# Gate broadcast for both expert layers split into four chunks with a semaphore each, and semaphore name lists trimmed per layer

A Trainium2 kernel in raw Bass, reviewed for correctness before it was run.

## The reference

~~~python
import numpy as np
import jax
import jax.numpy as jnp
def _softmax(x, axis=-1):
    return jax.nn.softmax(x, axis=axis)
def _gelu(x):
    return jax.nn.gelu(x, approximate=True)
def _silu(x):
    return jax.nn.silu(x)
def _sigmoid(x):
    return jax.nn.sigmoid(x)
def _layernorm(x, axis=-1, eps=1e-05):
    m = jnp.mean(x, axis=axis, keepdims=True)
    v = jnp.var(x, axis=axis, keepdims=True)
    return (x - m) / jnp.sqrt(v + eps)
def _scatter_add(tgt, idx, src, axis=0):
    return tgt.at[idx].add(src)
def _segment_sum(src, seg, n):
    return jax.ops.segment_sum(src, seg, n)
kernel_name = 'mk_flamingo_gated_d2_seqx_r8_1c8099'
def setup_inputs(seed: int=0):
    np.random.seed(seed)
    _w = jnp.asarray
    def _rec_inputs():
        import jax
        import jax.numpy as jnp
        _rk = jax.random.key(seed)
        x = -0.0002928 + 1 * jax.random.normal(jax.random.fold_in(_rk, 1), (8, 128, 128), jnp.float32)
        _lenS = 128 - jax.random.randint(jax.random.fold_in(_rk, 7), (8,), 0, max(1, 128 // 4) + 1, jnp.int32)
        _lenS2 = 128 - jax.random.randint(jax.random.fold_in(_rk, 8), (8,), 0, max(1, 128 // 4) + 1, jnp.int32)
        _ctx_1024P = jax.random.normal(jax.random.fold_in(_rk, 11), (8, 16, 128), jnp.float32)
        _ctx_1024c = jax.random.dirichlet(jax.random.fold_in(_rk, 511), 0.3 * jnp.ones((16,), jnp.float32), (8, 128))
        _ctx_1024t = jnp.einsum('bsk,bkd->bsd', _ctx_1024c, _ctx_1024P)
        _ctx_1024t = _ctx_1024t * jax.lax.rsqrt(jnp.mean(jnp.square(_ctx_1024t)) + 1e-12) * 0.953939
        ctx_1024 = -1.39393e-06 + 0.999914 * (_ctx_1024t + 0.3 * jax.random.normal(jax.random.fold_in(_rk, 611), (8, 128, 128), jnp.float32))
        _validS = jnp.arange(128)[None, :] < _lenS[:, None]
        _validS2 = jnp.arange(128)[None, :] < _lenS2[:, None]
        _causal = jnp.tril(jnp.ones((128, 128), dtype=bool))
        mask_BxS2_bf0 = jnp.logical_not(jnp.ones((8, 128), dtype=bool))
        _g = jax.random.normal(jax.random.fold_in(_rk, 9001), (2, 2), jnp.float32)
        _g = jnp.sign(_g) * jnp.maximum(jnp.abs(_g), 1.0) + (_g == 0) * 1.0
        g_xattn = _g[0]
        g_ffn = _g[1]
        return (x, ctx_1024, mask_BxS2_bf0, g_xattn, g_ffn)
    x, ctx_1024, mask_BxS2_bf0, g_xattn, g_ffn = _rec_inputs()
    def _L0_xattn_setup():
        import jax, jax.numpy as jnp
        import numpy as np
        DIM = 128
        HEADS = 16
        DIM_HEAD = 64
        INNER = HEADS * DIM_HEAD
        B, N = (2, 256)
        SCALE = DIM_HEAD ** (-0.5)
        key = jax.random.key(seed)
        ks = jax.random.split(key, 9)
        s_in = 1.0 / np.sqrt(DIM)
        s_inner = 1.0 / np.sqrt(INNER)
        return {'q': jax.random.normal(ks[0], (B, N, DIM), jnp.float32), 'k': jax.random.normal(ks[1], (B, N, DIM), jnp.float32), 'v': jax.random.normal(ks[2], (B, N, DIM), jnp.float32), 'Wq': jax.random.normal(ks[3], (DIM, INNER), jnp.float32) * s_in, 'Wk': jax.random.normal(ks[4], (DIM, INNER), jnp.float32) * s_in, 'Wv': jax.random.normal(ks[5], (DIM, INNER), jnp.float32) * s_in, 'Wo': jax.random.normal(ks[6], (INNER, DIM), jnp.float32) * s_inner, 'bo': jax.random.normal(ks[7], (DIM,), jnp.float32) * s_inner, 'mask': jnp.zeros((B, N), dtype=bool)}
    _L0_xattn_all = _L0_xattn_setup()
    _L0_xattn_in = {k: v for k, v in _L0_xattn_all.items() if k in ('Wq', 'Wk', 'Wv', 'Wo', 'bo')}
    del _L0_xattn_all
    def _L0_ffn_setup():
        import jax, jax.numpy as jnp
        import numpy as np
        B, S, D = (2, 256, 128)
        DFF = 256
        E_FFN = 8
        E_ZERO = 4
        E_TOT = E_FFN + E_ZERO
        TOP_K = 2
        key = jax.random.key(seed)
        k1, k2, k3, k4 = jax.random.split(key, 4)
        x = jax.random.normal(k1, (B, S, D), dtype=jnp.float32)
        gate_w = jax.random.normal(k2, (E_TOT, D), dtype=jnp.float32) * (1.0 / np.sqrt(D))
        expert_bias = jnp.zeros((E_TOT,), dtype=jnp.float32)
        w1 = jax.random.normal(k3, (E_FFN, DFF, D), dtype=jnp.float32) * (1.0 / np.sqrt(D))
        w2 = jax.random.normal(k4, (E_FFN, D, DFF), dtype=jnp.float32) * (1.0 / np.sqrt(DFF))
        return {'x': x, 'gate_w': gate_w, 'expert_bias': expert_bias, 'w1': w1, 'w2': w2}
    _L0_ffn_all = _L0_ffn_setup()
    _L0_ffn_in = {k: v for k, v in _L0_ffn_all.items() if k in ('gate_w', 'expert_bias', 'w1', 'w2')}
    del _L0_ffn_all
    def _L1_xattn_setup():
        import jax, jax.numpy as jnp
        import numpy as np
        D_MODEL = 128
        NUM_HEADS = 16
        D_HEAD = D_MODEL // NUM_HEADS
        B, LQ, LK = (4, 256, 256)
        key = jax.random.key(seed)
        ks = jax.random.split(key, 11)
        s = 1.0 / np.sqrt(D_MODEL)
        return {'query': jax.random.normal(ks[0], (B, LQ, D_MODEL), jnp.float32), 'key': jax.random.normal(ks[1], (B, LK, D_MODEL), jnp.float32), 'value': jax.random.normal(ks[2], (B, LK, D_MODEL), jnp.float32), 'Wq': jax.random.normal(ks[3], (D_MODEL, D_MODEL), jnp.float32) * s, 'bq': jax.random.normal(ks[4], (D_MODEL,), jnp.float32) * s, 'Wk': jax.random.normal(ks[5], (D_MODEL, D_MODEL), jnp.float32) * s, 'bk': jax.random.normal(ks[6], (D_MODEL,), jnp.float32) * s, 'Wv': jax.random.normal(ks[7], (D_MODEL, D_MODEL), jnp.float32) * s, 'bv': jax.random.normal(ks[8], (D_MODEL,), jnp.float32) * s, 'Wo': jax.random.normal(ks[9], (D_MODEL, D_MODEL), jnp.float32) * s, 'bo': jax.random.normal(ks[10], (D_MODEL,), jnp.float32) * s}
    _L1_xattn_all = _L1_xattn_setup()
    _L1_xattn_in = {k: v for k, v in _L1_xattn_all.items() if k in ('Wq', 'bq', 'Wk', 'bk', 'Wv', 'bv', 'Wo', 'bo')}
    del _L1_xattn_all
    def _L1_ffn_setup():
        import jax, jax.numpy as jnp
        import numpy as np
        BEST_K = 2
        def _expert(xf, w1, w3, w2):
            return jax.nn.silu(xf @ w1) * (xf @ w3) @ w2
        key = jax.random.key(seed)
        ks = jax.random.split(key, 9)
        E, S_sh, D, H = (8, 2, 128, 64)
        B, S = (2, 256)
        w = lambda k, shape: jax.random.normal(k, shape, dtype=jnp.float32) * 0.02
        return {'x': jax.random.normal(ks[0], (B, S, D), dtype=jnp.float32), 'router_w': w(ks[1], (D, E)), 'router_b': jnp.zeros((E,), dtype=jnp.float32), 'routed_w1': w(ks[2], (E, D, H)), 'routed_w3': w(ks[3], (E, D, H)), 'routed_w2': w(ks[4], (E, H, D)), 'shared_w1': w(ks[5], (S_sh, D, H)), 'shared_w3': w(ks[6], (S_sh, D, H)), 'shared_w2': w(ks[7], (S_sh, H, D))}
    _L1_ffn_all = _L1_ffn_setup()
    _L1_ffn_in = {k: v for k, v in _L1_ffn_all.items() if k in ('router_w', 'router_b', 'routed_w1', 'routed_w3', 'routed_w2', 'shared_w1', 'shared_w3', 'shared_w2')}
    del _L1_ffn_all
    return {'x': x, 'ctx_1024': ctx_1024, 'mask_BxS2_bf0': mask_BxS2_bf0, 'g_xattn': g_xattn, 'g_ffn': g_ffn, 'L0_xattn_Wq': _L0_xattn_in['Wq'], 'L0_xattn_Wk': _L0_xattn_in['Wk'], 'L0_xattn_Wv': _L0_xattn_in['Wv'], 'L0_xattn_Wo': _L0_xattn_in['Wo'], 'L0_xattn_bo': _L0_xattn_in['bo'], 'L0_ffn_gate_w': _L0_ffn_in['gate_w'], 'L0_ffn_expert_bias': _L0_ffn_in['expert_bias'], 'L0_ffn_w1': _L0_ffn_in['w1'], 'L0_ffn_w2': _L0_ffn_in['w2'], 'L1_xattn_Wq': _L1_xattn_in['Wq'], 'L1_xattn_bq': _L1_xattn_in['bq'], 'L1_xattn_Wk': _L1_xattn_in['Wk'], 'L1_xattn_bk': _L1_xattn_in['bk'], 'L1_xattn_Wv': _L1_xattn_in['Wv'], 'L1_xattn_bv': _L1_xattn_in['bv'], 'L1_xattn_Wo': _L1_xattn_in['Wo'], 'L1_xattn_bo': _L1_xattn_in['bo'], 'L1_ffn_router_w': _L1_ffn_in['router_w'], 'L1_ffn_router_b': _L1_ffn_in['router_b'], 'L1_ffn_routed_w1': _L1_ffn_in['routed_w1'], 'L1_ffn_routed_w3': _L1_ffn_in['routed_w3'], 'L1_ffn_routed_w2': _L1_ffn_in['routed_w2'], 'L1_ffn_shared_w1': _L1_ffn_in['shared_w1'], 'L1_ffn_shared_w3': _L1_ffn_in['shared_w3'], 'L1_ffn_shared_w2': _L1_ffn_in['shared_w2']}
def reference(x, ctx_1024, mask_BxS2_bf0, g_xattn, g_ffn, L0_xattn_Wq, L0_xattn_Wk, L0_xattn_Wv, L0_xattn_Wo, L0_xattn_bo, L0_ffn_gate_w, L0_ffn_expert_bias, L0_ffn_w1, L0_ffn_w2, L1_xattn_Wq, L1_xattn_bq, L1_xattn_Wk, L1_xattn_bk, L1_xattn_Wv, L1_xattn_bv, L1_xattn_Wo, L1_xattn_bo, L1_ffn_router_w, L1_ffn_router_b, L1_ffn_routed_w1, L1_ffn_routed_w3, L1_ffn_routed_w2, L1_ffn_shared_w1, L1_ffn_shared_w3, L1_ffn_shared_w2):
    import jax
    import jax.numpy as jnp
    def _L0_xattn_ref(q, k, v, Wq, Wk, Wv, Wo, bo, mask):
        import jax, jax.numpy as jnp
        import numpy as np
        DIM = 128
        HEADS = 16
        DIM_HEAD = 64
        INNER = HEADS * DIM_HEAD
        B, N = (2, 256)
        SCALE = DIM_HEAD ** (-0.5)
        b, n, _ = q.shape
        h, d = (HEADS, DIM_HEAD)
        def split_heads(x):
            return x.reshape(b, n, h, d).transpose(0, 2, 1, 3)
        qh = split_heads(q @ Wq)
        kh = split_heads(k @ Wk)
        vh = split_heads(v @ Wv)
        dots = jnp.einsum('bhid,bhjd->bhij', qh, kh) * SCALE
        mask_value = -jnp.finfo(dots.dtype).max
        dots = jnp.where(mask[:, None, None, :], mask_value, dots)
        causal = jnp.triu(jnp.ones((n, n), dtype=bool), k=1)
        dots = jnp.where(causal[None, None, :, :], mask_value, dots)
        attn = jax.nn.softmax(dots, axis=-1)
        out = jnp.einsum('bhij,bhjd->bhid', attn, vh)
        out = out.transpose(0, 2, 1, 3).reshape(b, n, h * d)
        return out @ Wo + bo
    def _L0_ffn_ref(x, gate_w, expert_bias, w1, w2):
        import jax, jax.numpy as jnp
        import numpy as np
        B, S, D = (2, 256, 128)
        DFF = 256
        E_FFN = 8
        E_ZERO = 4
        E_TOT = E_FFN + E_ZERO
        TOP_K = 2
        logits = jnp.einsum('btd,ed->bte', x, gate_w) + expert_bias
        topk_logits, topk_idx = jax.lax.top_k(logits, TOP_K)
        topk_w = jax.nn.softmax(topk_logits, axis=-1)
        onehot = jax.nn.one_hot(topk_idx, E_TOT, dtype=x.dtype)
        w = jnp.einsum('btk,btke->bte', topk_w, onehot)
        w_ffn = w[..., :E_FFN]
        w_zero = jnp.sum(w[..., E_FFN:], axis=-1)
        h = jax.nn.silu(jnp.einsum('btd,efd->btef', x, w1))
        y = jnp.einsum('btef,edf->bted', h, w2)
        out = jnp.einsum('bte,bted->btd', w_ffn, y) + w_zero[..., None] * x
        return out
    def _L1_xattn_ref(query, key, value, Wq, bq, Wk, bk, Wv, bv, Wo, bo):
        import jax, jax.numpy as jnp
        import numpy as np
        D_MODEL = 128
        NUM_HEADS = 16
        D_HEAD = D_MODEL // NUM_HEADS
        B, LQ, LK = (4, 256, 256)
        b = query.shape[0]
        q = (query @ Wq.T + bq).reshape(b, -1, NUM_HEADS, D_HEAD)
        k = (key @ Wk.T + bk).reshape(b, -1, NUM_HEADS, D_HEAD)
        v = (value @ Wv.T + bv).reshape(b, -1, NUM_HEADS, D_HEAD)
        scale = 1.0 / np.sqrt(D_HEAD).astype(np.float32)
        attn = jnp.einsum('bqhd,bkhd->bhqk', q, k) * scale
        attn = jax.nn.softmax(attn, axis=-1)
        out = jnp.einsum('bhqk,bkhd->bqhd', attn, v).reshape(b, -1, D_MODEL)
        return out @ Wo.T + bo
    def _L1_ffn_ref(x, router_w, router_b, routed_w1, routed_w3, routed_w2, shared_w1, shared_w3, shared_w2):
        import jax, jax.numpy as jnp
        import numpy as np
        BEST_K = 2
        def _expert(xf, w1, w3, w2):
            return jax.nn.silu(xf @ w1) * (xf @ w3) @ w2
        B, S, D = x.shape
        T = B * S
        xf = x.reshape(T, D)
        logits = xf @ router_w + router_b
        topk_vals, topk_idx = jax.lax.top_k(logits, BEST_K)
        sparse = jnp.full_like(logits, -jnp.inf)
        sparse = sparse.at[jnp.arange(T)[:, None], topk_idx].set(topk_vals)
        gates = jax.nn.softmax(sparse, axis=-1)
        routed = jax.vmap(_expert, in_axes=(None, 0, 0, 0))(xf, routed_w1, routed_w3, routed_w2)
        routed_out = jnp.einsum('etd,te->td', routed, gates)
        shared_out = jax.vmap(_expert, in_axes=(None, 0, 0, 0))(xf, shared_w1, shared_w3, shared_w2).sum(axis=0)
        return (routed_out + shared_out).reshape(B, S, D)
    x = x + jnp.tanh(g_xattn[0]) * _L0_xattn_ref(_layernorm(x, axis=-1), ctx_1024, ctx_1024, L0_xattn_Wq, L0_xattn_Wk, L0_xattn_Wv, L0_xattn_Wo, L0_xattn_bo, mask_BxS2_bf0)
    x = x + jnp.tanh(g_ffn[0]) * _L0_ffn_ref(_layernorm(x, axis=-1), L0_ffn_gate_w, L0_ffn_expert_bias, L0_ffn_w1, L0_ffn_w2)
    x = x + jnp.tanh(g_xattn[1]) * _L1_xattn_ref(_layernorm(x, axis=-1), ctx_1024, ctx_1024, L1_xattn_Wq, L1_xattn_bq, L1_xattn_Wk, L1_xattn_bk, L1_xattn_Wv, L1_xattn_bv, L1_xattn_Wo, L1_xattn_bo)
    x = x + jnp.tanh(g_ffn[1]) * _L1_ffn_ref(_layernorm(x, axis=-1), L1_ffn_router_w, L1_ffn_router_b, L1_ffn_routed_w1, L1_ffn_routed_w3, L1_ffn_routed_w2, L1_ffn_shared_w1, L1_ffn_shared_w3, L1_ffn_shared_w2)
    return x
_drawn_inputs = setup_inputs
def setup_inputs(seed=0):
    import zlib
    import numpy as np
    out = dict(_drawn_inputs(seed))
    spreads = {'g_ffn': (-1.0, 0.6), 'L0_ffn_expert_bias': (0.0, 0.1), 'L1_ffn_router_b': (0.0, 0.8)}
    factors = {'L1_xattn_bq': 2.918,
     'L1_xattn_bk': 8.0,
     'L1_ffn_router_w': 8.0,
     'L1_ffn_routed_w1': 8.0,
     'L1_ffn_routed_w3': 8.0,
     'L1_ffn_routed_w2': 8.0,
     'L1_ffn_shared_w1': 8.0,
     'L1_ffn_shared_w3': 8.0,
     'L1_ffn_shared_w2': 8.0}
    for name, (base, spread) in spreads.items():
        noise = np.random.default_rng([zlib.crc32(name.encode()), seed]).standard_normal(out[name].shape)
        drawn = base * np.exp(spread * noise) if base else spread * noise
        out[name] = jnp.asarray(drawn.astype(out[name].dtype))
    for name, factor in factors.items():
        out[name] = (out[name] * factor).astype(out[name].dtype)
    return out
~~~

## The kernel before

This version passed the check below.

Parts that the change does not touch are left out, as marked.

~~~python
import math
from contextlib import ExitStack
import concourse.bass as bass
from concourse import mybir
F32 = mybir.dt.float32
F32R = mybir.dt.float32r
BF16 = mybir.dt.bfloat16
U8 = mybir.dt.uint8
ALU = mybir.AluOpType
ACT = mybir.ActivationFunctionType
X = mybir.AxisListType.X
P = 128
B = 8
T = B * P
HALF = T // 2
HB = B // 2
H4 = 4
G = 4
DH0 = 64
SCALE0 = DH0 ** -0.5
DH1 = 8
SCALE1 = DH1 ** -0.5
GR = H4 * DH1
# ... lines 24 to 28 left out
MASKED = -float(2 ** 100)
EPS = 1e-5
N0 = 6
N1 = 2
def build(nc, x, ctxT, mask, g_x, g_f, w0, wo0, bo0, gw0, gb0, f0w1, f0w2,
          wqk1, bqk1, wv1, bv1, wo1, bo1, gw1, gb1, f1w13, f1w2,
          ident, causal, head_row, rev0, rev1, out):
    with ExitStack() as ctx:
        def sb(name, shape, dt=F32):
            return ctx.enter_context(nc.sbuf_tensor(name, shape, dt))
        def sem(name):
            return ctx.enter_context(nc.semaphore(name))
# ... lines 41 to 101 left out
        gbc = [sb(f"gbc{h}", [P, E0F, HALF]) for h in range(2)]
        hid = sb("hid", [P, 2, C0, HALF])
        y_g = sb("y_g", [P, 2, HALF])
        ew_hi = sb("ew_hi", [P, 2 * E0F * P], F32R)
        ew_lo = sb("ew_lo", [P, 2 * E0F * P], F32R)
        ew_raw = gbc[1][:].rearrange("p e t -> p (e t)")
        ew2 = sb("ew2", [P, E0F, C0, P])
        gate_dram = nc.dram_tensor("gate_dram", (4, E0, HALF), F32, kind="Internal").ap()
        bank = [ctx.enter_context(nc.psum_tensor(f"bank{i}", [P, 512], F32)) for i in range(8)]
        S_BANK, T_BANK, M_BANK, O_BANK, L_BANK = bank[0:2], bank[2:4], bank[4:6], bank[6], bank[7]
        def heads(b):
            return b[:, :].rearrange("p (h k) -> p h k", h=H4)
        def half(h):
            return slice(HALF * h, HALF * (h + 1))
        def seqs(h):
            return slice(HB * h, HB * (h + 1))
        def part_of_weights(n, part):
            if part == "v":
                return slice(512, 768), at[0]["wv_split"]
            return slice(0, 512 if n == 0 else 256), at[n]["w_split"]
        TILES1 = 2 * G * HB
        K_LO, Q_LO = slice(GR, 2 * GR), slice(2 * GR, 4 * GR)
        def by_seq(ap):
            return ap[:].rearrange("p (b k) -> p b k", b=HB)
        def bank1(r, j):
            return O_BANK if r < 2 else M_BANK[j]
        def pair1(u):
            return u if u < C1 else (u - 1) % C1
        def added(u):
            return u - u // E0F
        in_x, in_ctx, in_w, in_mask, in_misc, in_f0, in_w1, in_f1 = (
            sem(n) for n in ("in_x", "in_ctx", "in_w", "in_mask", "in_misc", "in_f0", "in_w1", "in_f1"))
        consts, ctx_hi, ctx_split, mask_done, tanh_done = (
            sem(n) for n in ("consts", "ctx_hi", "ctx_split", "mask_done", "tanh_done"))
        order = {e: [sem(f"{e}_order"), 0] for e in ("dve", "pool")}
        def link(eng, name, ins):
            c = order[name]
            c[1] += 1
            ins.then_inc(c[0], 1)
            eng.wait_ge(c[0], c[1])
        def named(prefix, names):
            return {n: sem(f"{prefix}_{n}") for n in names.split()}
        ln = [named(f"n{n}", "accT_t xz res stat rstd xn xnT_p xnT_hi xnT") for n in range(4)]
        at = [named(f"a{n}", "k_p q_p v_sb v_zero probsT_a w_in w_split wv_split wo_in b_in b_split proj q_ready k_ready v_p v_ready "
                    "scores nmax exp rsum probs_n probsT_p probsT o_p oT y_p acc "
                    "q_free k_free q_hi k_hi k_s") for n in range(2)]
        ex = [named(f"f{n}", "w_in w_hi w_lo wo_in h_p hid up y_p y_g acc "
                    "logit_p diff ediff gate gateT_p gateT gate_out gbc") for n in range(2)]
        fin_t, fin, stored = sem("fin_t"), sem("fin"), sem("stored")
        block = ctx.enter_context(nc.Block())
        @block.sync
        def _(sp):
            def spread(dst, src, n, s):
                sp.dma_start(dst, src.rearrange("(a t) -> a t", a=1).to_broadcast([P, n])).then_inc(s, 16)
            sp.dma_start(x_sb[:, seqs(0), :], x.rearrange("b t d -> t b d")[:, seqs(0), :]).then_inc(in_x, 16)
            sp.dma_start(ctx_f[:, half(0)], ctxT[:, half(0)]).then_inc(in_ctx, 16)
            sp.dma_start(w_raw[:], w0[0]).then_inc(at[0]["w_in"], 16)
            sp.dma_start(id_sb[:], ident).then_inc(in_w, 16)
            spread(mask_u8[:], mask, T, in_mask)
            sp.dma_start(causal_sb[:], causal).then_inc(in_mask, 16)
            sp.wait_ge(in_ctx, 16)
            sp.dma_start(ctx_f[:, half(1)], ctxT[:, half(1)]).then_inc(in_ctx, 16)
            for dst, src in ((col[:, 0:1], bo0), (col[:, 1:2], bo1), (col[:, 2:6], head_row)):
                sp.dma_start(dst, src).then_inc(in_misc, 16)
            spread(gates_in[:, 0:2], g_x, 2, in_misc)
            spread(gates_in[:, 2:4], g_f, 2, in_misc)
            sp.dma_start(x_sb[:, seqs(1), :], x.rearrange("b t d -> t b d")[:, seqs(1), :]).then_inc(in_f0, 16)
            sp.dma_start(gw_sb[0][:], gw0).then_inc(in_f0, 16)
            spread(gb_sb[0][:], gb0, E0, in_f0)
            spread(rev_sb[0][:], rev0, E0, in_f0)
            def row(src, i):
                return src[i] if isinstance(i, int) else src[bass.ds(i, 1)].rearrange("a p n -> (a p) n")
            def attention_weights(n, w_src, width, wo_src, wo_dst, b_src=None):
                a = at[n]
                def step(s, i, ahead):
                    if ahead is not None:
                        sp.wait_ge(a["w_split"], 2 * s + 2)
                        if n == 0:
                            sp.wait_ge(a["wv_split"], 2 * s + 2)
                        sp.dma_start(w_raw[:, 0:width], row(w_src, ahead)).then_inc(a["w_in"], 16)
                        if b_src is not None:
                            sp.wait_ge(a["b_split"], s + 1)
                            sp.dma_start(b_raw[:], row(b_src, ahead)).then_inc(a["b_in"], 16)
                    if not (isinstance(s, int) and s == 0):
                        sp.wait_ge(a["y_p"], s)
                    sp.dma_start(wo_dst, row(wo_src, i)).then_inc(a["wo_in"], 16)
                step(0, 0, 1)
                with sp.Fori(1, G - 1) as i:
                    step(i, i, i + 1)
                step(G - 1, G - 1, 0)
# ... lines 192 to 194 left out
            def expert_weights(n, w_src, w2_src):
                f, steps, width = ex[n], w_src.shape[0], w2_src.shape[2]
                if n:
                    sp.wait_ge(ex[0]["y_g"], 2 * E0F)
                sp.dma_start(ew_raw[:, 0:2 * P * steps].rearrange("p (e n) -> p e n", e=steps),
                             w_src.rearrange("e p n -> p e n")).then_inc(f["w_in"], 16)
                if n:
                    sp.wait_ge(ex[0]["y_p"], 2 * E0F)
                sp.dma_start(ew2[:, 0:steps].rearrange("p e c n -> p e (c n)")[:, :, 0:width],
                             w2_src.rearrange("e p n -> p e n")).then_inc(f["wo_in"], 16)
            def group_weights1(r):
                a = at[1]
                if r:
                    sp.wait_ge(a["w_split"], 2 * r)
                sp.dma_start(w_raw[:, 0:256], wqk1[r % G]).then_inc(a["w_in"], 16)
                if r:
                    sp.wait_ge(a["b_split"], r)
                sp.dma_start(b_raw[:], bqk1[r % G]).then_inc(a["b_in"], 16)
            expert_weights(0, f0w1, f0w2)
            attention_weights(0, w0, 768, wo0, wo_st[:].rearrange("p c n -> p (c n)"))
# ... lines 215 to 218 left out
            spread(rev_sb[1][:], rev1, E1, in_f1)
            sp.wait_ge(at[0]["w_split"], 4 * G)
            sp.wait_ge(at[0]["wv_split"], 4 * G)
            for r in range(3):
                group_weights1(r)
            expert_weights(1, f1w13, f1w2)
            for s in range(2 * G):
                if s + 3 < 2 * G:
                    group_weights1(s + 3)
                if s:
                    sp.wait_ge(at[1]["y_p"], s)
                sp.dma_start(wo1_st[0:GR, :], wo1[s % G]).then_inc(at[1]["wo_in"], 16)
            for h in range(2):
                sp.wait_ge(fin, h + 1)
                sp.dma_start(out.rearrange("b t d -> t b d")[:, seqs(h), :], xn[:, seqs(h), :]).then_inc(stored, 16)
            sp.wait_ge(stored, 32)
        @block.gpsimd
        def _(pool):
# ... lines 237 to 240 left out
            def split_experts(n, piece):
                f, w = ex[n], (E0F if n == 0 else C1) * 2 * P // 4
                sl = slice(w * piece, w * (piece + 1))
                pool.wait_ge(f["w_hi"], piece + 1)
                g.tensor_tensor(ew_lo[:, sl], ew_raw[:, sl], ew_hi[:, sl].bitcast(F32), ALU.subtract
                                ).then_inc(f["w_lo"], 1)
            def split_lo(n, s, part):
                sl, done = part_of_weights(n, part)
# ... lines 249 to 251 left out
            def norm(n, h):
                s = ln[n]
                pool.wait_ge(s["stat"], h + 1)
                if n == h == 0:
                    pool.wait_ge(consts, 3)
                link(pool, "pool", g.tensor_scalar(var_eps[:, seqs(h)], mv[:, seqs(h), 1], EPS, None, ALU.add))
                g.tensor_tensor(rstd[:, seqs(h)], var_eps[:, seqs(h)], neg_half[:, seqs(h)], ALU.pow
                                ).then_inc(s["rstd"], 1)
            def best_difference(n, h):
                pool.wait_ge(ex[n]["diff"], h + 1)
                g.tensor_tensor(rs[:, 3, :], euler[:], rs[:, 2, :], ALU.pow).then_inc(ex[n]["ediff"], 1)
            def zero_experts(h):
                pool.wait_ge(ex[0]["gate"], 2 * h + 2)
                g.tensor_tensor(xz[:, seqs(h), :], xn[:, seqs(h), :],
                                wzero[:, seqs(h)].unsqueeze(2).to_broadcast([P, HB, P]), ALU.mult
                                ).then_inc(ln[2]["xz"], 1)
            def normalise(a, s, t, flat=False):
                pool.wait_ge(a["rsum"], HB * s + t + 1)
# ... lines 270 to 342 left out
            attention0(((0, 1), (1, 0)))
            pool.wait_ge(at[0]["scores"], 2 * G * HB)
            g.memset(v1pad, 0.0).then_inc(at[1]["v_zero"], 1)
            split_lo(1, 0, "kq")
            experts(0, {0: lambda: norm(1, 1), 4: lambda: best_difference(0, 1), 6: lambda: zero_experts(1),
# ... lines 348 to 356 left out
        def _(act):
            sc = nc.scalar
            def split_experts(n, piece):
                f, w = ex[n], (E0F if n == 0 else C1) * 2 * P // 4
                sl = slice(w * piece, w * (piece + 1))
                act.wait_ge(f["w_in"], 16)
                if n and piece == 0:
                    act.wait_ge(ex[0]["h_p"], 4 * E0F)
                sc.activation(ew_hi[:, sl], ew_raw[:, sl], ACT.Copy).then_inc(f["w_hi"], 1)
            def split_hi(n, s, part, used):
                sl, done = part_of_weights(n, part)
                if used is not None:
                    act.wait_ge(*used)
                act.wait_ge(at[n]["w_in"], 16 * s + 16)
                sc.activation(w_hi[:, sl], w_raw[:, sl], ACT.Copy).then_inc(done, 1)
            def xnT_hi_copy(n, h):
                act.wait_ge(ln[n]["xnT_p"], h + 1)
                sc.activation(xnT_hi[:, half(h)], L_BANK[:], ACT.Copy).then_inc(ln[n]["xnT_hi"], 1)
            def softmax(a, s, t, flat=False):
                act.wait_ge(a["nmax"], HB * s + t + 1)
                if t >= 2 or flat and s:
                    act.wait_ge(a["probs_n"], HB * s + t - 1)
                for h in range(H4):
                    sc.activation(probs[:, t % 2, h, :], heads(S_BANK[t % 2])[:, h, :], ACT.Exp,
                                  bias=nmax[:, t % 2, h:h + 1], accum_out=sums[:, t % 2, h:h + 1]
                                  ).then_inc(a["exp"], 1)
            def queries0(s, p):
                a = at[0]
                act.wait_ge(a["proj"], N0 * s + 2 * p + 2)
                sc.activation(qT[:, p, :], M_BANK[1][:], ACT.Copy, scale=SCALE0).then_inc(a["q_ready"], 1)
            def values0(s, j):
                a = at[0]
                act.wait_ge(a["proj"], N0 * s + 5 + j)
                dst = vpad[:, 2 * j:2 * j + 2].rearrange("p b (c h) d -> p (b c) (h d)", h=2)
                src = M_BANK[j][:].rearrange("p (m d) -> p m d", m=4)
                for hh in range(2):
                    sc.activation(dst[:, :, 192 * hh:192 * hh + DH0], src[:, :, DH0 * hh:DH0 * (hh + 1)], ACT.Copy
                                  ).then_inc(a["v_ready"], 1)
            def junction0(s):
                for p in range(2):
                    queries0(s, p)
            def keys1(r):
                a = at[1]
                act.wait_ge(a["k_p"], r + 1)
                if r == 0:
                    act.wait_ge(at[0]["o_p"], 2 * G * HB)
                elif r > 1:
                    act.wait_ge(a["k_ready"], H4 * (r - 1))
                act.wait_ge(a["b_split"], r + 1)
                sc.activation(k1f[:, r % 2], bank1(r, 0)[:].rearrange("p (b k) -> p b k", b=HB), ACT.Identity,
                              bias=bqk[:, 1:2]).then_inc(a["k_free"], 1)
            def queries1(r):
                a = at[1]
                act.wait_ge(a["q_p"], r + 1)
                if r:
                    act.wait_ge(a["q_ready"], r)
                sc.activation(q1f, bank1(r, 1)[:].rearrange("p (b k) -> p b k", b=HB), ACT.Identity,
                              bias=bqk[:, 0:1], scale=SCALE1).then_inc(a["q_free"], 1)
            def probsT1(s):
                a = at[1]
                act.wait_ge(a["probsT_p"], HB * s + 3)
                act.wait_ge(a["o_p"], HB * s + 1)
                sc.activation(probsT[:, 0], heads(T_BANK[0]), ACT.Copy).then_inc(a["probsT_a"], 1)
            def slots1(hooks):
                for q in range(-1, TILES1):
                    s, t = divmod(q, HB)
                    if q + 1 < TILES1:
                        softmax(at[1], (q + 1) // HB, (q + 1) % HB, True)
                    if q >= 0 and t == 0 and s + 2 < 2 * G:
                        keys1(s + 2)
                    if q >= 0:
                        if t == 2:
                            probsT1(s)
                        if t == 1 and s + 2 < 2 * G:
                            queries1(s + 2)
                            if s + 3 < 2 * G:
                                split_hi(1, s + 3, "kq", (at[1]["q_p"], s + 3))
                    for hook in hooks.get((s, t), ()):
                        hook()
            def main(n, s, ahead):
                a = at[n]
                for t in range(HB):
                    softmax(a, s, t)
                    if n == 0 and t < 2:
                        values0(s, t)
                    if t == 1 and ahead:
                        split_hi(n, s + 1, "kq", (a["proj"], N0 * s + 4 if n == 0 else N1 * s + 2))
                    if t == 2 and ahead and n == 0:
                        split_hi(n, s + 1, "v", (a["proj"], N0 * s + 6))
            def gates_out(n, h):
                f, rows = ex[n], E0 if n == 0 else E1S
                act.wait_ge(f["gateT_p"], h + 1)
                if h or n:
                    prev, k = (ex[n], 16 * h) if h else (ex[0], 32)
                    act.wait_ge(prev["gate_out"], k)
                sc.activation(gateT[0:rows, :], L_BANK[0:rows, :], ACT.Copy).then_inc(f["gateT"], 1)
                act.wait_ge(f["gateT"], h + 1)
                act.dma_start(gate_dram[2 * n + h, 0:rows, :], gateT[0:rows, :]).then_inc(f["gate_out"], 16)
            def gates_in_(n, h):
                f = ex[n]
                act.wait_ge(f["gate_out"], 16 * (h + 1))
                if h:
                    act.wait_ge(f["w_lo"], 4)
                if n == 0:
                    act.dma_start(gbc[h][:], gate_dram[h:h + 1, 0:E0F, :].to_broadcast([P, E0F, HALF])
                                  ).then_inc(f["gbc"], 32)
                else:
                    rows = gate_dram[2 + h:3 + h, 0:E1S, :].rearrange("a (c j) t -> a j c t", j=2)
                    for j in range(2):
                        act.dma_start(gbc[h][F1 * j:F1 * (j + 1), 0:C1, :],
                                      rows[:, j].to_broadcast([F1, C1, HALF])).then_inc(f["gbc"], 16)
            def attention(n, junction, layers):
                for h in range(2):
                    layer, route = layers[h]
                    junction(G * h)
                    main(n, G * h, True)
                    split_experts(n, 2 * h)
                    junction(G * h + 1)
                    xnT_hi_copy(*layer)
                    main(n, G * h + 1, True)
                    split_experts(n, 2 * h + 1)
                    if route:
                        gates_out(*route)
                    with act.Fori(G * h + 2, G * h + G - h) as s:
                        junction(s)
                        main(n, s, True)
                junction(2 * G - 1)
                main(n, 2 * G - 1, False)
                gates_in_(n, 0)
            def expert(n, u):
                f = ex[n]
                for c in range(C0 if n == 0 else 1):
                    act.wait_ge(f["h_p"], 2 * u + c + 1)
                    if u >= 2:
                        act.wait_ge(f["y_p"], u - 1)
                    sc.activation(hid[:, u % 2, c, :], bank[2 * (u % 2) + c][:], ACT.Silu).then_inc(f["hid"], 1)
            def experts(n, hooks):
                steps = E0F if n == 0 else C1
                for u in range(2 * steps):
                    expert(n, u)
                    for hook in hooks.get(u, ()):
                        hook()
            def split_ctx(h):
                act.wait_ge(in_ctx, 16 * h + 16)
                sc.activation(ctxT_hi[:, half(h)], ctx_f[:, half(h)], ACT.Copy).then_inc(ctx_hi, 1)
            split_ctx(0)
            split_hi(0, 0, "kq", None)
            xnT_hi_copy(0, 0)
            split_hi(0, 0, "v", None)
            act.wait_ge(in_misc, 80)
            sc.activation(tanh_g[:], gates_in[:], ACT.Tanh).then_inc(tanh_done, 1)
            split_ctx(1)
            act.wait_ge(consts, 10)
# ... lines 510 to 525 left out
        def _(dve):
            v = nc.vector
            def residual_stats(n, h):
                s = ln[n]
                if n > 0:
                    dve.wait_ge(s["accT_t"], h + 1)
                    p_out = L_BANK[:].rearrange("p (b d) -> p b d", b=HB)
                    if n == 1 and h == 0:
                        dve.wait_ge(tanh_done, 1)
                    if n == 2:
                        dve.wait_ge(s["xz"], h + 1)
                        link(dve, "dve", v.tensor_tensor(xz[:, seqs(h), :], xz[:, seqs(h), :], p_out, ALU.add))
                        p_out = xz[:, seqs(h), :]
# ... lines 539 to 544 left out
                for b in range(HB * h, HB * (h + 1)):
                    ins = v.bn_aggr(mv[:, b, :], stats[:, b, :])
                ins.then_inc(s["stat"], 1)
            def normed(n, h):
                dve.wait_ge(ln[n]["rstd"], h + 1)
                dve.wait_ge(ln[n]["stat"], h + 1)
                for b in range(HB * h, HB * (h + 1)):
                    v.tensor_scalar(xn[:, b, :], x_sb[:, b, :], mv[:, b, 0:1], rstd[:, b:b + 1],
                                    ALU.subtract, ALU.mult).then_inc(ln[n]["xn"], 1)
            def xnT_lo_copy(n, h):
                s = ln[n]
                dve.wait_ge(s["xnT_hi"], h + 1)
                v.tensor_tensor(xnT_lo[:, half(h)], L_BANK[:], xnT_hi[:, half(h)].bitcast(F32), ALU.subtract
                                ).then_inc(s["xnT"], 1)
                if n % 2:
                    v.tensor_copy(xnT[:, half(h)], L_BANK[:]).then_inc(s["xnT"], 1)
            def route_best(n, h):
                f, ne = ex[n], E0 if n == 0 else E1
# ... lines 563 to 565 left out
                L = logit[:, :, 0:ne]
                dve.wait_ge(f["logit_p"], h + 1)
                link(dve, "dve", v.tensor_tensor(
                    L, L_BANK[:, 0:HB * ne].rearrange("p (b e) -> p b e", e=ne), over(gb_sb[n]), ALU.add))
# ... lines 570 to 577 left out
                first_best(t_(3), 1, 1)
                v.tensor_tensor(rs[:, 2, :], rs[:, 1, :], rs[:, 0, :], ALU.subtract).then_inc(f["diff"], 1)
            def route_gates(n, h):
                f, ne = ex[n], E0 if n == 0 else E1
                t_ = lambda k: rt[:, k, :, 0:ne]
                wide = lambda ap: ap.unsqueeze(2).to_broadcast([P, HB, ne])
                dve.wait_ge(f["ediff"], h + 1)
                link(dve, "dve", v.tensor_scalar(rs[:, 4, :], rs[:, 3, :], 1.0, None, ALU.add))
                link(dve, "dve", v.reciprocal(rs[:, 5, :], rs[:, 4, :]))
# ... lines 587 to 653 left out
            def biases1(s):
                a = at[1]
                dve.wait_ge(a["b_in"], 16 * s + 16)
                if s:
                    dve.wait_ge(a["q_free"], s)
                v.tensor_tensor(bqk[:], b_raw[:], bscale[:], ALU.mult).then_inc(a["b_split"], 1)
            def values_all1(h):
                a = at[1]
                dve.wait_ge(a["v_p"], h + 1)
                dve.wait_ge(in_w1, 32)
                v.tensor_tensor(v1_sb, (M_BANK[1] if h else O_BANK)[:].rearrange("p (b d) -> p b d", b=HB),
                                bv1_sb[:].unsqueeze(1).to_broadcast([P, HB, P]), ALU.add).then_inc(a["v_sb"], 1)
            def values1(r):
                a = at[1]
                dve.wait_ge(a["v_sb"], r // G + 1)
                if r == 0:
                    dve.wait_ge(a["v_zero"], 1)
                if r > 1:
                    dve.wait_ge(a["o_p"], HB * (r - 1))
                for hd in range(H4):
                    c = GR * (r % G) + DH1 * hd
                    v.tensor_copy(v1pad[:, r % 2, :, hd, DH1 * hd:DH1 * (hd + 1)], v1_sb[:, :, c:c + DH1]
                                  ).then_inc(a["v_ready"], 1)
            def key_hi1(r):
                a = at[1]
                dve.wait_ge(a["k_free"], r + 1)
                if r:
                    dve.wait_ge(a["k_s"], r)
                v.tensor_copy(by_seq(k1hi)[K_LO], k1f[K_LO, r % 2]).then_inc(a["k_hi"], 1)
            def query_hi1(r):
                a = at[1]
                dve.wait_ge(a["q_free"], r + 1)
                if r:
                    dve.wait_ge(a["q_ready"], r)
                v.tensor_copy(by_seq(q1hi)[Q_LO], q1f[Q_LO]).then_inc(a["q_hi"], 1)
            def spread_keys1(r, head_pair):
                a = at[1]
                dve.wait_ge(a["k_s"], r + 1)
                if r > 1:
                    dve.wait_ge(a["scores"], HB * (r - 1))
                for hd in head_pair:
                    v.tensor_scalar(k1pad[:, r % 2, :, hd, :], k1f[:, r % 2], col[:, 2 + hd:3 + hd], None, ALU.mult
                                    ).then_inc(a["k_ready"], 1)
            def slots1(hooks):
                a = at[1]
# ... lines 699 to 734 left out
                tile_max(a, s, 2)
                if other is not None:
                    add_output(n, s - 1, first, other)
                tile_rsum(a, s, 1)
                for work in mid:
                    work()
                tile_probsT(a, s, 0)
                tile_max(a, s, 3)
                tile_rsum(a, s, 2)
                tile_probsT(a, s, 1)
                tile_oT(n, s, 0)
                for work in end:
                    work()
            def attention(n, layers):
                for h in range(2):
                    layer, route = layers[h]
                    junction = lambda s, tail, group, values=False: tail_and_keys0(s, tail)
                    s0 = G * h
                    junction(s0, h > 0, 0, True)
                    if h == 0:
                        split_ctx(1)
                        make_mask(1)
                    main(n, s0, h, 0 if h else None, False,
                         mid=[lambda: residual_stats(*layer)], end=[lambda: normed(*layer)])
                    junction(s0 + 1, True, 1)
                    xnT_lo_copy(*layer)
                    main(n, s0 + 1, h, h, True,
                         mid=[lambda: route_best(*route)] if route else (),
                         end=[lambda: route_gates(*route)] if route else ())
                    with dve.Fori(2, G) as i:
                        junction(i + s0, True, i)
                        main(n, i + s0, h, h, False)
                s, a = 2 * G - 1, at[n]
                tile_rsum(a, s, 3)
                tile_probsT(a, s, 2)
                tile_oT(n, s, 1)
                tile_probsT(a, s, 3)
                tile_oT(n, s, 2)
                tile_oT(n, s, 3)
                add_output(n, s, False, 1)
            def expert0(u):
                f, h, e = ex[0], u // E0F, u % E0F
                if u in (0, E0F):
                    dve.wait_ge(f["gbc"], 32 * (h + 1))
                dve.wait_ge(f["y_p"], u + 1)
                if e == 0:
                    v.tensor_tensor(accT[:, half(h)], M_BANK[u % 2][:], gbc[h][:, e, :], ALU.mult).then_inc(f["y_g"], 1)
                else:
                    if u > 2:
                        dve.wait_ge(f["acc"], added(u - 2))
                    v.tensor_tensor(y_g[:, u % 2, :], M_BANK[u % 2][:], gbc[h][:, e, :], ALU.mult
                                    ).then_inc(f["y_g"], 1)
            def expert1_hidden(u):
                f, h, e, side = ex[1], u // C1, pair1(u), u % 2
                dve.wait_ge(f["hid"], u + 1)
                dve.wait_ge(f["h_p"], 2 * u + 2)
                up = v.tensor_tensor(hid[:, side, 1, :], hid[:, side, 0, :], bank[2 * side + 1][:], ALU.mult)
                if e == C1 - 1:
                    up.then_inc(f["up"], 2)
                else:
                    up.then_inc(f["up"], 1)
                    dve.wait_ge(f["gbc"], 32 * (h + 1))
                    dve.wait_ge(f["up"], 2 * u + 1)
                    v.tensor_tensor(hid[:, side, 1, :], hid[:, side, 1, :], gbc[h][:, e, :], ALU.mult
                                    ).then_inc(f["up"], 1)
            def expert1_output(u):
                f, h, e = ex[1], u // C1, u % C1
                dve.wait_ge(f["y_p"], u + 1)
                if e == 0:
                    v.tensor_copy(accT[:, half(h)], M_BANK[u % 2][:]).then_inc(f["acc"], 1)
                else:
                    dve.wait_ge(f["acc"], u)
                    v.tensor_tensor(accT[:, half(h)], M_BANK[u % 2][:], accT[:, half(h)], ALU.add
                                    ).then_inc(f["acc"], 1)
            def finish(h):
                dve.wait_ge(fin_t, h + 1)
                v.scalar_tensor_tensor(xn[:, seqs(h), :], L_BANK[:].rearrange("p (b d) -> p b d", b=HB),
                                       tanh_g[:, 3:4], x_sb[:, seqs(h), :], ALU.mult, ALU.add).then_inc(fin, 1)
            dve.wait_ge(in_x, 16)
            residual_stats(0, 0)
            def split_ctx(h):
                dve.wait_ge(ctx_hi, h + 1)
                v.tensor_tensor(ctxT_lo[:, half(h)], ctx_f[:, half(h)], ctxT_hi[:, half(h)].bitcast(F32), ALU.subtract
                                ).then_inc(ctx_split, 1)
            split_ctx(0)
            normed(0, 0)
            dve.wait_ge(in_w, 16)
            v.tensor_copy(id_bf[:], id_sb[:]).then_inc(mask_done, 1)
            xnT_lo_copy(0, 0)
            def make_mask(h):
                dve.wait_ge(in_mask, 32)
                v.scalar_tensor_tensor(maskb[:, seqs(h), :], by_seq(mask_u8[:, half(h)]), MASKED,
                                       causal_sb[:].unsqueeze(1).to_broadcast([P, HB, P]), ALU.mult, ALU.min
                                       ).then_inc(mask_done, 1)
            make_mask(0)
            dve.wait_ge(consts, 3)
            dve.wait_ge(in_misc, 80)
            dve.wait_ge(in_f0, 64)
            attention(0, (((0, 1), None), ((1, 0), (0, 0))))
            hooks = {0: lambda: residual_stats(1, 1), 1: lambda: normed(1, 1), 3: lambda: xnT_lo_copy(1, 1),
                     4: lambda: route_best(0, 1), 5: lambda: route_gates(0, 1),
                     E0F - 1: lambda: biases1(0), E0F: lambda: residual_stats(2, 0),
                     E0F + 1: lambda: (normed(2, 0), key_hi1(0)),
                     E0F + 2: lambda: values_all1(0),
# ... lines 839 to 866 left out
        def _(pe):
# ... lines 868 to 876 left out
            def acc_transposes(done, h):
                four_transposes(lambda b: accT[:, HALF * h + P * b:HALF * h + P * (b + 1)]).then_inc(done, 1)
            def xn_transposes(n, h):
                pe.wait_ge(ln[n]["xn"], HB * (h + 1))
                four_transposes(lambda b: xn[:, HB * h + b, :]).then_inc(ln[n]["xnT_p"], 1)
            def logits(n, h):
                ne = E0 if n == 0 else E1
                pe.wait_ge(ln[2 * n + 1]["xnT"], 2 * (h + 1))
                for b in range(HB):
                    o = HALF * h + P * b
                    ins = mm(L_BANK[:, ne * b:ne * (b + 1)], xnT[:, o:o + P], gw_sb[n][:], start=True, stop=True)
                ins.then_inc(ex[n]["logit_p"], 1)
            def gate_transposes(n, h):
                rows = E0 if n == 0 else E1S
                pe.wait_ge(ex[n]["gate"], (2 if n == 0 else 1) * (h + 1))
                for b in range(HB):
                    ins = nc.tensor.transpose(L_BANK[0:rows, P * b:P * (b + 1)], gate[:, b, 0:rows], id_sb[:])
                ins.then_inc(ex[n]["gateT_p"], 1)
            def key_or_query0(s, h, p, j):
                a = at[0]
                if p == j == 0:
                    if isinstance(s, int) and s % G == 0:
                        pe.wait_ge(ctx_split, h + 1)
                    pe.wait_ge(a["w_split"], 2 * s + 2)
                if p:
                    pe.wait_ge(a["k_ready"], 4 * s + 2) if j == 0 else pe.wait_ge(a["q_ready"], 2 * s + 1)
                elif j == 0 and not (isinstance(s, int) and s < 2):
                    pe.wait_ge(a["acc"], s - 1)
                elif j == 1 and not (isinstance(s, int) and s == 0):
                    pe.wait_ge(a["v_ready"], 4 * s)
                if isinstance(s, int) and s % G == 0 and j == 1 and p == 0:
                    pe.wait_ge(ln[0]["xnT"], h + 1)
                o = P * p + (0 if j else 256)
                three(M_BANK[j][:], (w_hi[:, o:o + P], w_lo[:, o:o + P]),
                      [m[:, half(h)] for m in ((xnT_hi, xnT_lo) if j else (ctxT_hi, ctxT_lo))]
                      ).then_inc(a["proj"], 1)
            def project_values0(s, h, j):
                a = at[0]
                pe.wait_ge(a["k_ready"], 4 * s + 4) if j == 0 else pe.wait_ge(a["q_ready"], 2 * s + 2)
                if j == 0:
                    pe.wait_ge(a["wv_split"], 2 * s + 2)
# ... lines 918 to 1188 left out
def kernel(**inp):
# ... lines 1190 to 1201 left out
    group = lambda bias: np.tile(bias.reshape(G, GR), (1, 4)).T
    four = lambda w: np.tile(w.reshape(G, GR, P).transpose(0, 2, 1), (1, 1, 4))
# ... lines 1204 to 1224 left out
    args = {k: nc.dram_tensor(f"in_{k}", v.shape, mybir.dt.from_np(v.dtype), kind="ExternalInput").ap()
            for k, v in arrays.items()}
    out = nc.dram_tensor("out_x", (B, P, P), F32, kind="ExternalOutput").ap()
# ... lines 1228 to 1231 left out
~~~

## The change

The gate rows that scale expert outputs are broadcast from `gate_dram` to all partitions of `gbc[h]`. The change breaks that broadcast into four chunks, each with its own semaphore in `gates_back`, so the Vector engine can start on the first experts while later gate rows are still arriving. Layer 1 loads only the four routed pairs, since the shared pair takes no gate. The `named` lists are cut to the semaphores each layer uses, which more than pays for the eight new ones.

~~~diff
--- before.py
+++ after.py
@@ -140,14 +140,16 @@
             ins.then_inc(c[0], 1)
             eng.wait_ge(c[0], c[1])
         def named(prefix, names):
             return {n: sem(f"{prefix}_{n}") for n in names.split()}
-        ln = [named(f"n{n}", "accT_t xz res stat rstd xn xnT_p xnT_hi xnT") for n in range(4)]
-        at = [named(f"a{n}", "k_p q_p v_sb v_zero probsT_a w_in w_split wv_split wo_in b_in b_split proj q_ready k_ready v_p v_ready "
-                    "scores nmax exp rsum probs_n probsT_p probsT o_p oT y_p acc "
-                    "q_free k_free q_hi k_hi k_s") for n in range(2)]
-        ex = [named(f"f{n}", "w_in w_hi w_lo wo_in h_p hid up y_p y_g acc "
-                    "logit_p diff ediff gate gateT_p gateT gate_out gbc") for n in range(2)]
+        ln = [named(f"n{n}", "accT_t xz stat rstd xn xnT_p xnT_hi xnT") for n in range(4)]
+        tiles = "scores nmax exp rsum probs_n probsT_p probsT o_p oT y_p acc"
+        at = [named("a0", "w_in w_split wv_split wo_in proj q_ready k_ready v_ready " + tiles),
+              named("a1", "w_in w_split wo_in b_in b_split k_p q_p k_free q_free k_hi q_hi k_s k_ready q_ready "
+                    "v_p v_sb v_zero v_ready probsT_a " + tiles)]
+        ex = [named(f"f{n}", "w_in w_hi w_lo wo_in h_p hid y_p acc logit_p diff ediff gate gateT_p gateT "
+                    "gate_out " + ("up" if n else "y_g")) for n in range(2)]
+        gates_back = [[sem(f"gates_back{n}_{c}") for c in range(4)] for n in range(2)]
         fin_t, fin, stored = sem("fin_t"), sem("fin"), sem("stored")
         block = ctx.enter_context(nc.Block())
         @block.sync
         def _(sp):
@@ -456,16 +458,18 @@
                 f = ex[n]
                 act.wait_ge(f["gate_out"], 16 * (h + 1))
                 if h:
                     act.wait_ge(f["w_lo"], 4)
-                if n == 0:
-                    act.dma_start(gbc[h][:], gate_dram[h:h + 1, 0:E0F, :].to_broadcast([P, E0F, HALF])
-                                  ).then_inc(f["gbc"], 32)
-                else:
-                    rows = gate_dram[2 + h:3 + h, 0:E1S, :].rearrange("a (c j) t -> a j c t", j=2)
-                    for j in range(2):
-                        act.dma_start(gbc[h][F1 * j:F1 * (j + 1), 0:C1, :],
-                                      rows[:, j].to_broadcast([F1, C1, HALF])).then_inc(f["gbc"], 16)
+                for c in range(4):
+                    if n == 0:
+                        pair = slice(2 * c, 2 * c + 2)
+                        act.dma_start(gbc[h][:, pair], gate_dram[h:h + 1, pair, :].to_broadcast([P, 2, HALF])
+                                      ).then_inc(gates_back[0][c], 16)
+                    else:
+                        for j in range(2):
+                            act.dma_start(gbc[h][F1 * j:F1 * (j + 1), c, :],
+                                          gate_dram[2 + h, 2 * c + j:2 * c + j + 1, :].to_broadcast([F1, HALF])
+                                          ).then_inc(gates_back[1][c], 16)
             def attention(n, junction, layers):
                 for h in range(2):
                     layer, route = layers[h]
                     junction(G * h)
@@ -773,10 +777,10 @@
                 tile_oT(n, s, 3)
                 add_output(n, s, False, 1)
             def expert0(u):
                 f, h, e = ex[0], u // E0F, u % E0F
-                if u in (0, E0F):
-                    dve.wait_ge(f["gbc"], 32 * (h + 1))
+                if e % 2 == 0:
+                    dve.wait_ge(gates_back[0][e // 2], 16 * (h + 1))
                 dve.wait_ge(f["y_p"], u + 1)
                 if e == 0:
                     v.tensor_tensor(accT[:, half(h)], M_BANK[u % 2][:], gbc[h][:, e, :], ALU.mult).then_inc(f["y_g"], 1)
                 else:
@@ -792,9 +796,9 @@
                 if e == C1 - 1:
                     up.then_inc(f["up"], 2)
                 else:
                     up.then_inc(f["up"], 1)
-                    dve.wait_ge(f["gbc"], 32 * (h + 1))
+                    dve.wait_ge(gates_back[1][e], 32 * (h + 1))
                     dve.wait_ge(f["up"], 2 * u + 1)
                     v.tensor_tensor(hid[:, side, 1, :], hid[:, side, 1, :], gbc[h][:, e, :], ALU.mult
                                     ).then_inc(f["up"], 1)
             def expert1_output(u):
~~~

## The check

The check is the build for the chip, then a run in the instruction-level simulator with its race detector on. The run must end, and the outputs must be finite and agree with the reference within bounds. The ways it can end:

A. it passes
B. a data race: two accesses to the same memory (SBUF, PSUM or DRAM) that nothing orders, a PSUM bank conflict among them
C. a semaphore race: a wait that different increments can meet, or an increment or clear that is not ordered with a wait and can change what the wait sees
D. deadlock or hang: instructions wait on each other for ever, whether the build finds the cycle, the simulator stops, or the run times out
E. NaN or inf turns up in an output or on the way
F. wrong values: finite, but they differ from the reference by more than the check allows
G. a read of memory that was never written or still holds another tile's data, or an access out of bounds
H. the build refuses the kernel: no space, an operand or instruction that the hardware rules do not allow, or a check of the builder such as low-precision accumulation
I. the chip stops the program with an error

## The review, before the run

**Semaphore names.** The old lists come to 154 semaphores and the new ones to 139. No visible line uses a dropped name on the layer that lost it. `wv_split` and `proj` are used through `at[0]`. `b_in`, `b_split`, `k_free`, `q_free`, `v_sb` and `k_s` are used through `at[1]`. `up` appears only in expert layer 1 and `y_g` only in layer 0. `b_split` in `attention_weights` is guarded by `b_src is not None`. A use in unseen lines would be a KeyError; this is a small risk.

**Shapes and indices.** In layer 0, `gbc[h][:, pair]` is [128, 2, 512], and its source broadcasts [1, 2, 512] from rows 2c and 2c+1. In layer 1, row `2 * c + j` goes to partitions `F1*j..` of pair c, the same as the old `(c j)` rearrangement. Pair `C1 - 1` is no longer loaded. `expert1_hidden` skips the multiply when `e == C1 - 1`, so nothing unwritten is read.

**Counts.** Layer 0 adds 16 per chunk and half, and the wait is `16 * (h + 1)`. An odd expert relies on the preceding even one's wait, on the same engine. Layer 1 adds 2 x 16 per chunk and half, and the wait is `32 * (h + 1)`. The totals match, so no wait starves.

**Buffer reuse.** `gbc[1]` doubles as `ew_raw`; `act.wait_ge(f["w_lo"], 4)` still protects it for h=1. The reload waits on `ex[0]["y_g"]` at `2 * E0F`, after every layer-0 read. These orders are unchanged.

**Ordering of the two halves on one semaphore.** This is the place that deserves the least trust. Each `gates_back[0][c]` is incremented by the h=0 DMA and again by the h=1 DMA. The h=0 wait is safe if it has passed before the h=1 DMA can start incrementing, or if ACT has itself waited for the h=0 broadcast. The Trainium skill's DMA page says that two DMAs in flight on one semaphore can fill each other's count, and that queue order does not order completion. ACT itself never waits for the h=0 broadcast.

In the old code the DVE waited for the entire h=0 broadcast at u=0. `route_gates(0, 1)` ran at DVE hook 5, and its `gate` increments lead through `gate_transposes` and `gates_out` to `gates_in_(0, 1)`. The h=0 completion therefore came before the h=1 issue.

Now the h=0 waits fall at u=0, 2, 4 and 6 for chunks 0 to 3. Chunks 0 to 2 still precede hook 5. Chunk 3 is waited on in `expert0(6)`, after `route_gates(0, 1)` has released the chain.

Another path could order chunk 3. `expert(n, u)` on ACT waits `y_p >= u - 1`. If PE waits to reuse the double-buffered `M_BANK`, that implies only that the DVE has finished about expert u-4. ACT would need to be near u=10 before issuing the h=1 DMAs. `expert0(8)` needs those gates, so a hook around 6 or 7 is far more likely. At that point the DVE is proven only past about expert 3.

The wait `gates_back[0][3] >= 16` can then be met by increments from either DMA. In practice the h=0 data lands long before, so values would be right, but a race detector has no order to rely on. SP's `sp.wait_ge(in_ctx, 16)` before the second context load orders exactly this kind of pair, which suggests the check insists on it.

In layer 1 the h=0 waits fall at u=0 to 3. They are safe if `route_gates(1, 1)` comes at hook 3 or later; those lines are not shown.

**Numerics and deadlock.** The arithmetic is unchanged. Every new wait has an earlier producer, and no cycle is added.

Chances: A 24%, B 4%, C 61%, D 3%, E 1%, F 1%, G 1%, H 4%, I 1%.

Forecast: C

## The result

The version failed with a semaphore race.

~~~text
SemaphoreRace: Activation (I-983) increments semaphore 231:gates_back0_3 from 16 to 32 and is not ordered after DVE (I-1942)'s wait for it >= 16, which can be met by Activation (I-923) (incremented it to 16) and also by this update: on hardware the wait may pass after either.
~~~

## The repair

A later version passed the same check. Against the failing version:

~~~diff
--- before.py
+++ after.py
@@ -453,18 +453,19 @@
                     act.wait_ge(prev["gate_out"], k)
                 sc.activation(gateT[0:rows, :], L_BANK[0:rows, :], ACT.Copy).then_inc(f["gateT"], 1)
                 act.wait_ge(f["gateT"], h + 1)
                 act.dma_start(gate_dram[2 * n + h, 0:rows, :], gateT[0:rows, :]).then_inc(f["gate_out"], 16)
             def gates_in_(n, h):
                 f = ex[n]
                 act.wait_ge(f["gate_out"], 16 * (h + 1))
                 if h:
                     act.wait_ge(f["w_lo"], 4)
+                    act.wait_ge(*((f["y_g"], E0F - 1) if n == 0 else (f["up"], 2 * (C1 - 1))))
                 for c in range(4):
                     if n == 0:
                         pair = slice(2 * c, 2 * c + 2)
                         act.dma_start(gbc[h][:, pair], gate_dram[h:h + 1, pair, :].to_broadcast([P, 2, HALF])
                                       ).then_inc(gates_back[0][c], 16)
                     else:
                         for j in range(2):
                             act.dma_start(gbc[h][F1 * j:F1 * (j + 1), c, :],
                                           gate_dram[2 + h, 2 * c + j:2 * c + j + 1, :].to_broadcast([F1, HALF])
~~~

## Why

**The fault.** `gates_in_(0, h)` runs twice. Each run issues, for every chunk c, one broadcast ending in `.then_inc(gates_back[0][c], 16)`. `gates_back0_3` therefore gets exactly two updates: 0 to 16 from the h=0 DMA (I-923 in the message) and 16 to 32 from the h=1 DMA (I-983).

The waits are in `expert0`: `if e % 2 == 0:` then `dve.wait_ge(gates_back[0][e // 2], 16 * (h + 1))`. Index 3 needs e=6, and a threshold of 16 needs h=0, so I-1942 is the wait at u=6. It is meant to see the h=0 DMA alone. It is sound only if the h=1 DMA cannot increment before the h=0 DMA has fully landed, which holds if this wait has already passed or if ACT has itself waited for the h=0 broadcast.

**Why nothing orders the two.** Before its h=1 DMAs, ACT waits for `gate_out` at 32 and `w_lo` at 4. The `gate_out` wait leads back through `gates_out(0, 1)` and `gate_transposes(0, 1)` to the gates from `route_gates(0, 1)`, which stands at DVE hook 5. The chain can therefore prove DVE progress up to hook 5. The wait at u=6 comes later in the DVE's order, so the chain says nothing about it.

ACT also never waits for its own h=0 broadcast. The semaphore may thus reach 16 through either DMA, which is what the message states.

The waits for chunks 0 to 2 stand at u=0, 2 and 4, before hook 5. That the tool names index 3 agrees with this.

The earlier version waited for the whole h=0 broadcast at once, `if u in (0, E0F)`, so that wait stood at u=0, well before hook 5. Splitting the broadcast moved the last first-half wait past the event that releases the second half.

**The repair.** One line in `gates_in_` does it, under `if h:`. In layer 0 it waits for `y_g` at `E0F - 1`, which is 7. Each `expert0(u)` adds one to `y_g`, so 7 means u=0 to 6 have completed. The wait at u=6 precedes the multiply of u=6 on the same engine, so all four first-half waits have passed when ACT issues the h=1 DMAs.

In layer 1 it waits for `up` at `2 * (C1 - 1)`. Each trip of `expert1_hidden` adds two, so this covers the first C1 - 1 trips, which hold all first-half waits on `gates_back[1]`.

This is a cure and does not merely quiet the check: the second increment can no longer happen before the wait. It costs ACT a wait, but in layer 0 the h=1 gates are first needed at u=8, later than u=6.

The trimmed name lists, the chunk slices and the totals per semaphore have nothing to do with the fault.

**Not settled.** The tool reports one race. Whether layer 1 also raced is not shown; the repair guards both layers in one line, and neither half was run alone. The body of the DVE loop that calls the hooks, the hook in which ACT calls `gates_in_(0, 1)` and PE's waits on the `M_BANK` pair are in lines left out. The message itself confirms that no order came from them.

## On a chip

It could do harm: the Trainium skill's page on DMA bandwidth and descriptors says that two DMAs in flight on one semaphore can fill each other's count, so the DVE could multiply by rows of `gbc[0]` that have not fully landed. That needs the h=0 chunk 3 to be still incomplete when the h=1 chunk 3 begins. By the code the h=1 chunks are released from DVE hook 5, after the DVE has passed its wait for the h=0 chunk 2, so wrong values look unlikely, but no hardware run is shown.

## The review in hindsight

The forecast was right. The step that decided it was placing each wait against the event that releases the second half: "Chunk 3 is waited on in `expert0(6)`, after `route_gates(0, 1)` has released the chain." It compared this with the old wait at u=0 and so found why the earlier version passed. It also named the exact semaphore index that the tool reported.

One statement went further than the code allows. "In practice the h=0 data lands long before, so values would be right" is a claim about timing that no line proves and no run shows. The estimate that the DVE is proven only past about expert 3 rested on PE waits in lines left out; the review did word that part as an assumption.

## What to carry to other kernels

When one wait on a reused semaphore is split into several later waits, list for each its place in the waiting engine's order, and check that the next round's increment is issued after the last of them, or at least after the earlier round's DMA has completed. Matching totals do not help: here every count was right and the wait at 16 could still be met by the second DMA. A chain of dependencies proves progress only up to the point where it leaves the waiting engine. The fix here was for the issuer to wait on something the consumer signals after its last wait of the round; `sp.wait_ge(in_ctx, 16)` shows another form, in which the issuer waits for the earlier DMA itself.
